# A change to a kernel

A Trainium2 kernel in Tile for eight cores. Each change is traced through the code before it is run; then its result is given, and at the end why.

## The inputs

From the reference program:

~~~python
kernel_name = 'mk_adaln_d1_jaxref_r8_4522d5'
~~~

The reference program's inputs, by name, type and shape, before any split over the cores:

~~~text
L0_attn_x: bfloat16 [4, 512, 128]
L0_attn_Wq: bfloat16 [128, 128]
L0_attn_bq: bfloat16 [128]
L0_attn_Wk: bfloat16 [128, 128]
L0_attn_bk: bfloat16 [128]
L0_attn_Wv: bfloat16 [128, 128]
L0_attn_bv: bfloat16 [128]
L0_attn_Wo: bfloat16 [128, 128]
L0_attn_bo: bfloat16 [128]
L0_attn_gamma: bfloat16 [128]
L0_attn_beta: bfloat16 [128]
L0_ffn_gate_w: bfloat16 [128, 8]
L0_ffn_gate_b: bfloat16 [8]
L0_ffn_w1: bfloat16 [8, 128, 512]
L0_ffn_b1: bfloat16 [8, 512]
L0_ffn_w2: bfloat16 [8, 512, 128]
L0_ffn_b2: bfloat16 [8, 128]
L0_ffn_ln_g: bfloat16 [128]
L0_ffn_ln_b: bfloat16 [128]
L0_c: bfloat16 [4, 128]
L0_wmod: bfloat16 [128, 768]
~~~

## The kernel

This version passes the check below.

~~~python
import numpy as np
import ml_dtypes
from concourse import mybir
import concourse.bass as bass
import concourse.tile as tile
F = mybir.ActivationFunctionType
A = mybir.AluOpType
ET = mybir.EngineType
BF = mybir.dt.bfloat16
F32 = mybir.dt.float32
GROUPS = [list(range(8))]
EPS = 1e-5
TEMP = 0.9
SCALE = 1.0 / float(np.sqrt(8.0))
NEG = -1.0e37
def input_shard_spec():
    return {
        "L0_attn_x": (("core_a", "core_b"), None, None),
        "L0_c": (("core_a", "core_b"), None),
    }
def _consts():
    p = np.arange(128)
    ident = np.eye(128)
    ones_v = np.zeros((128, 4, 32))
    for v in range(4):
        ones_v[:, v, 8 * v : 8 * v + 8] = 1.0
    qmask = np.zeros((128, 4))
    for v in range(4):
        qmask[:, v] = (p // 8) % 4 == v
    ind = np.zeros((128, 4, 128))
    for c in range(4):
        ind[c, c] = ind[32 + c, c] = 1.0
    return np.concatenate([ident, qmask, ones_v.reshape(128, 128), ind.reshape(128, 512)], axis=1)
def _masks():
    p = np.arange(128)
    kc, kp = p // 64, p % 64
    q = np.arange(64)
    return np.stack([np.where(2 * kp[:, None] + kc[:, None] <= 2 * q[None, :] + par, 0.0, NEG) for par in range(2)])
def kernel(tc, ins, outs):
    nc = tc.nc
    x, out = ins["L0_attn_x"], outs[0]
    w1, w2 = ins["L0_ffn_w1"], ins["L0_ffn_w2"]
    P = 128
    cst_np = _consts().astype(ml_dtypes.bfloat16)
    NCST = cst_np.shape[1]
    cst_d = nc.inline_tensor(cst_np, name="cst")
    msk_d = nc.inline_tensor(_masks().astype(ml_dtypes.bfloat16), name="msk")
    idf_d = nc.inline_tensor(np.eye(128, dtype=np.float32), name="idf")
    with (
        tc.sbuf_pool(name="c", bufs=1) as cp,
        tc.sbuf_pool(name="wk", bufs=2) as wk,
        tc.sbuf_pool(name="big", bufs=3) as bp,
        tc.psum_pool(name="ps", bufs=1) as pp,
        tc.manual_schedule(engines={ET.PE, ET.Activation, ET.DVE, ET.Pool, ET.SP}),
    ):
        spare = []
        def ps_S():
            if spare:
                spare.append(spare.pop(0))
                return spare[-1]
            return pp.tile([P, 1024], F32, name="S", tag="S", bufs=2)
        def ps_m(shape, dt=F32, name="m"):
            return pp.tile(shape, dt, name=name, tag="m", bufs=2)
        held = []
        def ps_acc(i):
            return held[i] if held else pp.tile([P, 512], F32, name="po", tag=("O", "Sm")[i], bufs=1)
        def sb(shape, dt, name):
            return cp.tile(shape, dt, name=name)
        fin = [sb([P, 128], BF, f"fin{t}") for t in range(2)]
        every = [sb([P, 8, 128], BF, f"every{t}") for t in range(2)]
        xa = sb([P, 2, 256], BF, "xa")
        cst = sb([P, NCST], BF, "cst")
        ccol = sb([P, 1], BF, "ccol")
        bq = sb([P, 1], F32, "bq")
        mask = sb([P, 64], BF, "mask")
        wq, wkk, wv, wo = (sb([P, 128], BF, n) for n in ("wq", "wkk", "wv", "wo"))
        wmod = sb([P, 768], BF, "wmod")
        bv = sb([P, 128], BF, "bv")
        rows = sb([P, 4, 128], BF, "rows")
        bo = sb([1, 128], BF, "bo")
        gwf = sb([P, 8], F32, "gwf")
        gbr = sb([P, 8], F32, "gbr")
        b1t = sb([36, 4, 128], BF, "b1t")
        b2 = sb([8, 128], BF, "b2")
        w1s = sb([P, 8, 512], BF, "w1s")
        w2s = sb([P, 8, 4, 128], BF, "w2s")
        idf = sb([P, 128], F32, "idf")
        xo = sb([P, 2, 128], BF, "xo")
        def rowb(name):
            return ins[name][:].partition_broadcast(P)
        def colv(ap):
            return ap.rearrange("(p o) -> p o", o=1)
        nc.scalar.preload_act_table_set("natural_log_exp_and_others")
        nc.sync.dma_start(out=xa[:], in_=x[0].rearrange("(h p c) d -> p h (c d)", h=2, c=2))
        nc.scalar.dma_start(out=ccol[:], in_=colv(ins["L0_c"][0, :]))
        nc.scalar.dma_start(out=wmod[:], in_=ins["L0_wmod"][:, :])
        nc.scalar.dma_start(out=cst[:, 0:260], in_=cst_d[:, 0:260])
        pid_sp = nc.sync.partition_id()
        par_sp = pid_sp % 2
        nc.sync.dma_start(out=mask[:].unsqueeze(1), in_=msk_d.rearrange("r k q -> k r q")[:, bass.ds(par_sp, 1), :])
        nc.gpsimd.dma_start(out=wkk[:], in_=ins["L0_attn_Wk"][:, :])
        nc.gpsimd.dma_start(out=wq[:], in_=ins["L0_attn_Wq"][:, :])
        nc.gpsimd.dma_start(out=bq[:], in_=colv(ins["L0_attn_bq"][:]))
        nc.gpsimd.dma_start(out=wv[:], in_=ins["L0_attn_Wv"][:, :])
        nc.gpsimd.dma_start(out=bv[:], in_=rowb("L0_attn_bv"))
        nc.sync.dma_start(out=rows[:, 0, :], in_=rowb("L0_attn_gamma"))
        nc.sync.dma_start(out=rows[:, 1, :], in_=rowb("L0_attn_beta"))
        xv = x[0].rearrange("(t p r) d -> p t r d", t=2, r=2)
        nc.sync.dma_start(out=xo[:].unsqueeze(2), in_=xv[:, :, bass.ds(par_sp, 1), :])
        nc.sync.dma_start(out=wo[:], in_=ins["L0_attn_Wo"][:, :])
        nc.sync.dma_start(out=bo[:], in_=ins["L0_attn_bo"][:].rearrange("(o d) -> o d", o=1))
        nc.sync.dma_start(out=w1s[:], in_=w1[:, :, :].rearrange("e d f -> d e f"))
        nc.sync.dma_start(out=cst[0:36, 260:], in_=cst_d[0:36, 260:])
        b1v = ins["L0_ffn_b1"][:, :].rearrange("(g h) (c p) -> h c g p", h=2, c=4)
        for hh in range(2):
            nc.sync.dma_start(out=b1t[32 * hh : 32 * hh + 4], in_=b1v[hh])
        nc.sync.dma_start(out=idf[:], in_=idf_d[:, :])
        nc.sync.dma_start(out=b2[:], in_=ins["L0_ffn_b2"][:, :])
        nc.gpsimd.dma_start(out=gwf[:], in_=ins["L0_ffn_gate_w"][:, :])
        nc.gpsimd.dma_start(out=gbr[:], in_=rowb("L0_ffn_gate_b"))
        nc.sync.dma_start(out=rows[:, 2, :], in_=rowb("L0_ffn_ln_g"))
        nc.sync.dma_start(out=rows[:, 3, :], in_=rowb("L0_ffn_ln_b"))
        nc.sync.dma_start(out=w2s[:], in_=w2[:, :, :].rearrange("e (c p) d -> p e c d", c=4))
        ident = cst[:, 0:128]
        qmask = cst[:, 128:132]
        onesv = cst[:, 132:260].rearrange("p (v m) -> p v m", v=4)
        ind = cst[:, 260:772]
        dz = sb([P, 512], BF, "dz")
        nc.vector.memset(dz[:], 0.0)
        epst = sb([P, 1], F32, "epst")
        nc.vector.memset(epst[:], EPS)
        vz = sb([P, 4, 544], BF, "vz")
        nc.vector.memset(vz[:], 0.0)
        onec = sb([P, 1], BF, "onec")
        nc.vector.memset(onec[:], 1.0)
        sel = sb([16, 16, 128], F32, "sel")
        ones = sb([1, 128], BF, "ones")
        nc.vector.memset(ones[:], 1.0)
        zt = [sb([P, 128], BF, f"zt{t}") for t in range(2)]
        mhalf = sb([P, 2], F32, "mhalf")
        nc.vector.memset(mhalf[:], -0.5)
        warm = pp.tile([P, 512], F32, name="warm", tag="O", bufs=1)
        def dummy(n):
            for _ in range(n):
                nc.tensor.matmul(warm[:], dz[:, 0:128], dz[:], start=True, stop=True)
        pid_pe = nc.tensor.partition_id()
        par_pe = pid_pe % 2
        dummy(6)
        def ln_stats(src, n, tag):
            st = wk.tile([P, n, 6], F32, name="st" + tag)
            for i in range(n):
                nc.vector.bn_stats(st[:, i, :], src(i))
            return st
        def ln_aggr(st, n, tag):
            mv = wk.tile([P, n, 2], F32, name="mv" + tag)
            for i in range(n):
                nc.vector.bn_aggr(mv[:, i, :], st[:, i, :])
            return mv
        def ln_rows(src, n, tag):
            return ln_aggr(ln_stats(src, n, tag), n, tag)
        def rstd_act(mv, n, tag):
            ln = wk.tile([P, n], F32, name="ln" + tag)
            rs = wk.tile([P, n], F32, name="rs" + tag)
            nc.scalar.activation(ln[:], mv[:, :, 1], F.Ln, bias=epst[:])
            nc.scalar.activation(rs[:], ln[:], F.Exp, scale=-0.5)
            return rs
        def rstd_pool(mv, n, tag):
            rs = wk.tile([P, n], F32, name="rs" + tag)
            ve = wk.tile([P, n], F32, name="ve" + tag)
            nc.vector.tensor_scalar(ve[:], mv[:, :, 1], EPS, None, op0=A.add)
            nc.gpsimd.tensor_tensor(rs[:], ve[:], mhalf[:, 0:n], op=A.pow)
            return rs
        hT = sb([P, 2, 2, 2, 64], BF, "hT")
        kT = sb([P, 2, 2, 128], BF, "kT")
        qT = sb([P, 4, 2, 128], BF, "qT")
        cf = sb([P, 4], F32, "cf")
        silu = sb([P, 1], BF, "silu")
        modc = sb([P, 4], F32, "modc")
        pm = ps_m([P, 4], name="pm")
        sa, ca1, sbc, cb1 = (modc[:, i : i + 1] for i in range(4))
        def xrow(h):
            return lambda i: xa[:, h, 128 * i : 128 * i + 128]
        def z_op(z, h, mv, rs):
            for i in range(2):
                nc.vector.tensor_scalar(z[:, i, :], xrow(h)(i), mv[:, i, 0:1], rs[:, i : i + 1], op0=A.subtract, op1=A.mult)
        nc.scalar.activation(cf[:, 0:1], ccol[:], F.Exp, scale=-1.0)
        mv0 = ln_rows(xrow(0), 2, "a0")
        nc.vector.tensor_scalar(cf[:, 1:2], cf[:, 0:1], 1.0, None, op0=A.add)
        rs0 = rstd_act(mv0, 2, "a0")
        nc.vector.reciprocal(cf[:, 2:3], cf[:, 1:2])
        nc.vector.tensor_tensor(silu[:], ccol[:], cf[:, 2:3], op=A.mult)
        for i, ch in enumerate((0, 1, 3, 4)):
            nc.tensor.matmul(pm[:, i : i + 1], wmod[:, 128 * ch : 128 * ch + 128], silu[:], start=True, stop=True)
        z0 = wk.tile([P, 2, 128], BF, name="z")
        z_op(z0, 0, mv0, rs0)
        nc.vector.tensor_copy(modc[:, 0::2], pm[:, 0::2])
        nc.vector.tensor_scalar(modc[:, 1::2], pm[:, 1::2], 1.0, None, op0=A.add)
        def h_half(h, z):
            pt = ps_m([P, 2, 128], BF, name="pt")
            for i in range(2):
                nc.tensor.transpose(pt[:, i, :], z[:, i, :], ident)
            nc.vector.tensor_scalar(
                hT[:, h].rearrange("d j c i -> d c j i"), pt[:].rearrange("d c (j i) -> d c j i", j=2), ca1, sa, op0=A.mult, op1=A.add
            )
        def fill(ap, k, start=True):
            for i in range(k):
                nc.tensor.matmul(ap, dz[:, 0:128], dz[:, 0 : ap.shape[-1]], start=start and i == 0, stop=True, skip_group_check=True)
        def k_half(h, eng, k=0):
            pk = ps_m([P, 256], name="pk")
            fill(pk[:], k)
            nc.tensor.matmul(pk[:], wkk[:], hT[:, h].rearrange("d j c i -> d (j c i)"), start=True, stop=True)
            if eng == "act":
                nc.scalar.activation(kT[:, h].rearrange("d c p -> d (c p)"), pk[:], F.Copy)
            else:
                nc.vector.tensor_copy(kT[:, h].rearrange("d c p -> d (c p)"), pk[:])
        def q_half(h):
            pq = ps_m([P, 128], name="pq")
            hv = hT[:, h].rearrange("d j c i -> d j (c i)")
            nc.tensor.matmul(pq[:].rearrange("e (j i) -> e j i", j=2), wq[:], hv[:, :, bass.ds(par_pe * 64, 64)], start=True, stop=True)
            nc.vector.scalar_tensor_tensor(
                qT[:, :, h, :],
                pq[:].unsqueeze(1).to_broadcast([P, 4, 128]),
                bq[:],
                qmask.unsqueeze(2).to_broadcast([P, 4, 128]),
                op0=A.add,
                op1=A.mult,
            )
        def v_half(h):
            pv = ps_m([P, 2, 128], name="pv")
            for i in range(2):
                nc.tensor.matmul(pv[:, i, :], hT[:, h, i].rearrange("d c i -> d (c i)"), wv[:], start=True, stop=True)
            for i in range(2):
                dst = vz[:, 2 * h + i, :].rearrange("p (v x) -> p v x", x=136)[:, :, 0:128].rearrange("p v (g m) -> p v g m", g=4)[:, :, :, 0:8]
                nc.vector.tensor_tensor(
                    dst,
                    pv[:, i, :].rearrange("p (g v d) -> p v g d", g=4, v=4),
                    bv[:].rearrange("p (g v d) -> p v g d", g=4, v=4),
                    op=A.add,
                )
        vzm = vz[:, :, 0:512].rearrange("p j (v g m) -> p j v g m", v=4, g=4)
        st1 = wk.tile([P, 2, 6], F32, name="sta1")
        nc.vector.bn_stats(st1[:, 0, :], xrow(1)(0))
        h_half(0, z0)
        dummy(1)
        nc.vector.bn_stats(st1[:, 1, :], xrow(1)(1))
        mv1 = ln_aggr(st1, 2, "a1")
        k_half(0, "act")
        q_half(0)
        steps = [(t, j, gp) for t in range(2) for j in range(2 + 2 * t) for gp in range(2)]
        S_of, P_of, O_of = {}, {}, {}
        def width(t, j):
            return 64 if j == 2 * t + 1 else 128
        def alloc_S(n):
            t, j, gp = steps[n]
            w = width(t, j)
            diag = j >= 2 * t
            S = ps_S()
            if w == 128:
                Sv = S[:].rearrange("k (g v q) -> k g v q", g=2, v=4)
            else:
                Sv = S[:].rearrange("k (g x) -> k g x", g=2)[:, :, 0:256].rearrange("k g (v q) -> k g v q", v=4)
            if diag:
                for g2 in range(2):
                    nc.tensor.matmul(
                        Sv[:, g2, :, 0:64], ident, mask[:].unsqueeze(1).to_broadcast([P, 4, 64]), start=True, stop=False, skip_group_check=True
                    )
            S_of[n] = Sv
        def emit_S(n):
            t, j, gp = steps[n]
            w = width(t, j)
            q0 = 128 - w
            diag = j >= 2 * t
            if n not in S_of:
                alloc_S(n)
            Sv = S_of[n]
            for g2 in range(2):
                g = 2 * gp + g2
                lh = kT[32 * g : 32 * g + 32, j // 2, j % 2, :]
                nc.tensor.matmul(Sv[:, g2], lh, qT[32 * g : 32 * g + 32, :, t, q0:], start=not diag, stop=True, skip_group_check=True)
        def emit_exp(n):
            t, j, gp = steps[n]
            w = width(t, j)
            pT = bp.tile([P, 2, 4, w], BF, name="pT", tag=f"pT{w}", bufs=4)
            nc.scalar.activation(pT[:], S_of.pop(n), F.Exp, scale=SCALE)
            P_of[n] = pT
        def emit_PV(t, j, n, k):
            w = width(t, j)
            q0 = 128 - w
            if j == 0:
                O_of[t] = (ps_acc(0), ps_acc(1))
            po, psm = O_of[t]
            pts = [P_of.pop(n - 1), P_of.pop(n)]
            fill(psm[:, 128:512], k, j == 0)
            last = j == 2 * t + 1
            for v in range(4):
                st = j == 0 and v == 0
                en = last and v == 3
                for g in range(4):
                    nc.tensor.matmul(
                        po[32 * g : 32 * g + 32, q0:128], vzm[:, j, v, g, :], pts[g // 2][:, g % 2, v, :], start=st, stop=en, skip_group_check=True
                    )
                for g in range(4):
                    nc.tensor.matmul(
                        psm[32 * g : 32 * g + 32, q0:128], onesv[:, v, :], pts[g // 2][:, g % 2, v, :], start=st, stop=en, skip_group_check=True
                    )
        G1 = sb([P, 128], F32, "G1")
        B1 = sb([P, 128], F32, "B1")
        G3 = sb([P, 128], F32, "G3")
        B3 = sb([P, 128], F32, "B3")
        xb = sb([P, 2, 128], F32, "xb")
        x1 = sb([P, 2, 128], F32, "x1")
        x1b = sb([P, 2, 128], F32, "x1b")
        pg = sb([P, 2, 8], F32, "pg")
        pgT = sb([8, 2, 128], BF, "pgT")
        acc = [sb([P, 128], F32, f"acc{t}") for t in range(2)]
        sg = sb([P, 2, 128], F32, "sg")
        gg = sb([P, 2, 128], F32, "gg")
        gr = sb([P, 2, 128], F32, "gr")
        silub = sb([P, 128], BF, "silub")
        silo = sb([P, 128], BF, "silo")
        def mod_rows_a():
            nc.gpsimd.tensor_tensor(cf[:, 3:4], ccol[:], cf[:, 2:3], op=A.mult)
            nc.gpsimd.tensor_copy(silub[:], cf[:, 3:4].to_broadcast([P, 128]))
            nc.gpsimd.tensor_tensor(silo[:], cf[:, 3:4].to_broadcast([P, 128]), silub[:], op=A.subtract)
        def mod_rows_b():
            pr = ps_m([P, 2, 128], name="pr")
            for i, ch in enumerate((2, 5)):
                nc.tensor.matmul(pr[:, i, :], silub[:], wmod[:, 128 * ch : 128 * ch + 128], start=True, stop=False)
                nc.tensor.matmul(pr[:, i, :], silo[:], wmod[:, 128 * ch : 128 * ch + 128], start=False, stop=True)
            nc.vector.tensor_copy(gr[:], pr[:])
        def clamp(i):
            g, s_, o = gr[:, i, :], sg[:, i, :], gg[:, i, :]
            nc.gpsimd.tensor_scalar(s_, g, 0.0, 2.0, op0=A.is_ge, op1=A.mult)
            nc.gpsimd.tensor_scalar(s_, s_, 1.0, None, op0=A.subtract)
            nc.gpsimd.tensor_tensor(o, g, s_, op=A.mult)
            nc.gpsimd.tensor_scalar(o, o, 0.25, None, op0=A.max)
            nc.gpsimd.tensor_tensor(o, o, s_, op=A.mult)
        def mod_rows_c():
            clamp(0)
            nc.gpsimd.tensor_tensor(G1[:], gg[:, 0, :], rows[:, 0, :], op=A.mult)
            nc.gpsimd.tensor_tensor(B1[:], gg[:, 0, :], rows[:, 1, :], op=A.mult)
            for t in range(2):
                nc.gpsimd.tensor_tensor(xb[:, t, :], xo[:, t, :], B1[:], op=A.add)
        def mod_rows_d():
            clamp(1)
            nc.gpsimd.tensor_tensor(G3[:], gg[:, 1, :], rows[:, 2, :], op=A.mult)
            nc.gpsimd.tensor_tensor(B3[:], gg[:, 1, :], rows[:, 3, :], op=A.mult)
        rr = [sb([P, 128], F32, f"rr{t}") for t in range(2)]
        py_of, oT_of = {}, {}
        def norm(t, hi):
            po, psm = O_of[t]
            if not hi:
                oT_of[t] = wk.tile([P, 128], BF, name="oT")
            c0, c1 = (64, 128) if hi else (0, 64)
            nc.vector.reciprocal(rr[t][:, c0:c1], psm[:, c0:c1])
            nc.vector.tensor_tensor(oT_of[t][:, c0:c1], po[:, c0:c1], rr[t][:, c0:c1], op=A.mult)
        lgs = [sb([P, 8], F32, f"lg{t}") for t in range(2)]
        nbs = [sb([P, 1], F32, f"nb{t}") for t in range(2)]
        def post(t):
            norm(t, True)
            yield
            py = ps_m([P, 128], name="py")
            nc.tensor.matmul(py[:], ones[:], bo[:], start=True, stop=False)
            nc.tensor.matmul(py[:], oT_of[t][:], wo[:], start=False, stop=True)
            yield
            mv = ln_rows(lambda i: py[:], 1, "y")
            rs = rstd_pool(mv, 1, "y")
            ty = wk.tile([P, 128], F32, name="ty")
            nc.vector.scalar_tensor_tensor(ty[:], py[:], mv[:, 0, 0:1], G1[:], op0=A.subtract, op1=A.mult)
            yield
            nc.vector.scalar_tensor_tensor(x1[:, t, :], ty[:], rs[:], xb[:, t, :], op0=A.mult, op1=A.add)
            mv = ln_rows(lambda i: x1[:, t, :], 1, "x")
            rs = rstd_pool(mv, 1, "x")
            yield
            z2 = wk.tile([P, 128], F32, name="z2")
            nc.vector.tensor_scalar(z2[:], x1[:, t, :], mv[:, 0, 0:1], rs[:], op0=A.subtract, op1=A.mult)
            yield
            pz = ps_m([P, 128], name="pz")
            nc.tensor.transpose(pz[:], z2[:], idf[:])
            yield
            nc.vector.tensor_scalar(zt[t][:], pz[:], cb1, sbc, op0=A.mult, op1=A.add)
            h2 = wk.tile([P, 128], F32, name="h2")
            nc.vector.tensor_scalar(h2[:], pz[:], cb1, sbc, op0=A.mult, op1=A.add)
            yield
            pl = ps_m([P, 8], name="pl")
            nc.tensor.matmul(pl[:], h2[:], gwf[:], start=True, stop=True)
            yield
            lg, nb = lgs[t], nbs[t]
            nc.vector.tensor_tensor(lg[:], pl[:], gbr[:], op=A.add)
            top = wk.tile([P, 8], F32, name="top")
            nc.vector.max(top[:], lg[:])
            th = wk.tile([P, 8], F32, name="th")
            nc.vector.tensor_scalar(nb[:], top[:, 0:1], top[:, 1:2], -0.5 / TEMP, op0=A.add, op1=A.mult)
            yield
            nc.scalar.activation(th[:], lg[:], F.Tanh, bias=nb[:], scale=1.0 / TEMP)
            yield
            nc.vector.tensor_scalar(th[:], th[:], 0.5, 0.5, op0=A.mult, op1=A.add)
            nc.vector.scalar_tensor_tensor(pg[:, t, :], lg[:], top[:, 1:2], th[:], op0=A.is_ge, op1=A.mult)
            ppg = ps_m([8, 128], name="ppg")
            nc.tensor.transpose(ppg[:], pg[:, t, :], idf[:])
            yield
            nc.vector.tensor_copy(pgT[:, t, :], ppg[:])
            pb = ps_m([P, 128], name="pb")
            nc.tensor.matmul(pb[:], pgT[:, t, :], b2[:], start=True, stop=True)
            yield
            nc.vector.tensor_tensor(acc[t][:], pb[:], acc[t][:], op=A.add)
        H_of, G_of, Y_of, T_of, A_of = {}, {}, {}, {}, {}
        def ffn1(t, ep):
            S = ps_S()
            Sv = S[:].rearrange("f (e c q) -> f e c q", e=2, c=4)
            for e2 in range(2):
                r0 = 32 * e2
                nc.tensor.matmul(
                    Sv[:, e2].rearrange("f c q -> f (c q)"), b1t[r0 : r0 + 4, ep, :], ind[r0 : r0 + 4, :], start=True, stop=False, skip_group_check=True
                )
            for e2 in range(2):
                e = 2 * ep + e2
                for c in range(4):
                    nc.tensor.matmul(
                        Sv[:, e2, c, :], w1s[:, e, 128 * c : 128 * c + 128], zt[t][:], start=False, stop=True, skip_group_check=True
                    )
            H_of[t, ep] = Sv
            T_of[t, ep] = S
        def gelu(t, ep):
            G = bp.tile([P, 2, 4, 128], BF, name="G", tag="G", bufs=3)
            Sv = H_of.pop((t, ep))
            if (t, ep) == (1, 3):
                for e2 in range(2):
                    nc.scalar.activation(G[:, e2], Sv[:, e2], F.Gelu)
            else:
                nc.scalar.activation(G[:], Sv, F.Gelu)
            G_of[t, ep] = G
        def ffn2(t, ep):
            G = G_of.pop((t, ep))
            pfa = ps_acc(ep % 2)
            pf = pfa[:, 0:256].rearrange("p (e d) -> p e d", e=2)
            A_of[ep % 2] = pfa
            for e2 in range(2):
                e = 2 * ep + e2
                for c in range(4):
                    nc.tensor.matmul(pf[:, e2, :], G[:, e2, c, :], w2s[:, e, c, :], start=c == 0, stop=c == 3)
            Y_of[t, ep] = pf
        def combine(t, ep):
            pf = Y_of.pop((t, ep))
            for e2 in range(2):
                e = 2 * ep + e2
                if e == 0:
                    nc.vector.tensor_scalar(acc[t][:], pf[:, e2, :], pg[:, t, e : e + 1], None, op0=A.mult)
                else:
                    nc.vector.scalar_tensor_tensor(acc[t][:], pf[:, e2, :], pg[:, t, e : e + 1], acc[t][:], op0=A.mult, op1=A.add)
        def finish(t):
            mv = ln_rows(lambda i: acc[t][:], 1, "f")
            rs = rstd_pool(mv, 1, "f")
            tf = wk.tile([P, 128], F32, name="tf")
            nc.vector.scalar_tensor_tensor(tf[:], acc[t][:], mv[:, 0, 0:1], G3[:], op0=A.subtract, op1=A.mult)
            nc.vector.scalar_tensor_tensor(fin[t][:], tf[:], rs[:], x1b[:, t, :], op0=A.mult, op1=A.add)
        ov = out[:, :, :].rearrange("b (t p r) d -> t p b (r d)", t=2, r=2)
        def gather(t):
            with tc.collective(replica_groups=GROUPS, shared_outs=[every[t][:]], sems=1, stream=t) as cc:
                cc.remote_dma_broadcast_einops(every[t][:], fin[t][:], remote_sem=cc.sems[0], repeat="R p f -> S p R f")
                cc.wait_inc(cc.sems[0], 16, acquire=[every[t][:]])
            nc.sync.dma_start(out=ov[t], in_=every[t][:].rearrange("p (b r) d -> p b (r d)", b=4))
        okt = [sb([P, 2, 128], BF, f"ok{t}") for t in range(2)]
        flag = sb([1, 1], mybir.dt.int32, "flag")
        def check_rows(t):
            nc.gpsimd.tensor_scalar(okt[t][:, 0, :], rr[t][:], 1e-30, None, op0=A.is_ge)
            nc.gpsimd.tensor_scalar(okt[t][:, 1, :], rr[t][:], 1e30, None, op0=A.is_le)
        def check_sum():
            pc = ps_m([1, 128], name="pc")
            for i in range(4):
                nc.tensor.matmul(pc[:], onec[:], okt[i // 2][:, i % 2, :], start=i == 0, stop=i == 3)
            nc.vector.tensor_reduce(flag[:], pc[:], axis=mybir.AxisListType.X, op=A.min)
        def exact_attention(t):
            mx = cp.tile([P, 16], F32, name="mx", tag="mx", bufs=1)
            nc.vector.memset(mx[:], NEG)
            own = [n for n in range(len(steps)) if steps[n][0] == t]
            for n in own:
                _, j, gp = steps[n]
                w = width(t, j)
                emit_S(n)
                Sv = S_of.pop(n)
                sc = cp.tile([P, 2, 4, 128], F32, name="sc", tag="sc", bufs=1)
                if w < 128:
                    nc.vector.memset(sc[:], NEG)
                nc.vector.tensor_copy(sc[:, :, :, 128 - w :], Sv)
                for g2 in range(2):
                    pq = ps_m([P, 4, 128], name="pq")
                    for v in range(4):
                        nc.tensor.transpose(pq[:, v, :], sc[:, g2, v, :], idf[:])
                    m4 = wk.tile([P, 4], F32, name="m4")
                    nc.vector.tensor_reduce(m4[:], pq[:], axis=mybir.AxisListType.X, op=A.max)
                    mh = mx[:, 8 * gp + 4 * g2 : 8 * gp + 4 * g2 + 4]
                    nc.vector.tensor_tensor(mh, mh, m4[:], op=A.max)
            nc.vector.tensor_scalar(mx[:], mx[:], -1.0, None, op0=A.mult)
            pq = ps_m([16, 128], name="pq")
            nc.tensor.transpose(pq[:], mx[:], idf[:])
            mxT = cp.tile([16, 128], F32, name="mxT", tag="mxT", bufs=1)
            nc.vector.tensor_copy(mxT[:], pq[:])
            for n in own:
                _, j, gp = steps[n]
                q0 = 128 - width(t, j)
                emit_S(n)
                for i in range(8):
                    h = 8 * gp + i
                    nc.tensor.matmul(
                        S_of[n][:, i // 4, i % 4, :], sel[:, h, :], mxT[:, q0:], start=False, stop=True, skip_group_check=True
                    )
                emit_exp(n)
                if gp == 1:
                    emit_PV(t, j, n, 0)
            norm(t, False)
        gens = {}
        def adv(t, k=1):
            if t not in gens:
                gens[t] = post(t)
            for _ in range(k):
                next(gens[t], None)
        def x1b_op(t):
            nc.gpsimd.tensor_tensor(x1b[:, t, :], x1[:, t, :], B3[:], op=A.add)
        def hook(n):
            if n == 0:
                q_half(1)
                mod_rows_b()
            elif n == 1:
                pass
            elif n == 2:
                norm(0, False)
                k_half(1, "dve")
            elif n == 3:
                mod_rows_c()
            elif n == 4:
                adv(0)
                v_half(1)
            elif n == 5:
                adv(0)
                adv(0)
            elif n == 6:
                adv(0)
            elif n == 7:
                adv(0)
                mod_rows_d()
            elif n == 8:
                adv(0)
                adv(0)
            elif n == 9:
                adv(0)
                norm(1, False)
                check_rows(0)
            elif n == 10:
                ffn1(0, 0)
            elif n == 11:
                adv(1)
                adv(0)
        ve1 = wk.tile([P, 2], F32, name="ve1")
        rs1 = wk.tile([P, 2], F32, name="rs1")
        nc.gpsimd.tensor_scalar(ve1[:], mv1[:, :, 1], EPS, None, op0=A.add)
        nc.gpsimd.tensor_tensor(rs1[:], ve1[:], mhalf[:], op=A.pow)
        mod_rows_a()
        alloc_S(0)
        v_half(0)
        emit_S(0)
        alloc_S(1)
        emit_S(1)
        dummy(1)
        z1 = wk.tile([P, 2, 128], BF, name="z")
        z_op(z1, 1, mv1, rs1)
        h_half(1, z1)
        FILL = {1: 1, 3: 1, 5: 0, 7: 0, 9: 0, 11: 0}
        for n, (t, j, gp) in enumerate(steps):
            emit_exp(n)
            if n + 2 < len(steps):
                emit_S(n + 2)
            if gp == 1:
                emit_PV(t, j, n, FILL[n])
            hook(n)
        nc.scalar.preload_act_table_set("gelu_and_others")
        ffn1(0, 1)
        adv(1)
        adv(1)
        check_rows(1)
        x1b_op(0)
        gelu(0, 0)
        adv(0)
        ffn1(0, 2)
        ffn2(0, 0)
        adv(0)
        adv(1)
        gelu(0, 1)
        ffn1(0, 3)
        combine(0, 0)
        ffn2(0, 1)
        adv(1)
        adv(1)
        adv(0)
        adv(1)
        combine(0, 1)
        gelu(0, 2)
        ffn1(1, 0)
        ffn2(0, 2)
        adv(1)
        adv(0)
        combine(0, 2)
        gelu(0, 3)
        ffn1(1, 1)
        adv(1)
        ffn2(0, 3)
        check_sum()
        combine(0, 3)
        flag_v = nc.values_load(flag[0:1, 0:1], engines=(ET.PE, ET.Activation, ET.DVE, ET.Pool, ET.SP), min_val=0, max_val=512)
        spare.extend(T_of[1, ep] for ep in range(2))
        held.extend(A_of[i] for i in range(2))
        def ffn_tail():
            gelu(1, 0)
            adv(1)
            ffn1(1, 2)
            ffn2(1, 0)
            adv(1)
            finish(0)
            x1b_op(1)
            gelu(1, 1)
            combine(1, 0)
            ffn1(1, 3)
            ffn2(1, 1)
            adv(1)
            gelu(1, 2)
            combine(1, 1)
            ffn2(1, 2)
            adv(1)
            gelu(1, 3)
            combine(1, 2)
            ffn2(1, 3)
        with tc.If(flag_v >= 512, preferred_fallthrough_block=True) as cmp:
            state = dict(H_of)
            ffn_tail()
        with cmp.Else():
            H_of.update(state)
            nc.scalar.preload_act_table_set("natural_log_exp_and_others")
            for h in range(16):
                nc.vector.tensor_copy(sel[:, h, :], idf[0:16, h : h + 1].to_broadcast([16, 128]))
            for t in range(2):
                exact_attention(t)
                gens[t] = post(t)
                adv(t, 8)
                if t == 0:
                    nc.scalar.preload_act_table_set("gelu_and_others")
                    x1b_op(0)
                    adv(0, 3)
                    for ep in range(4):
                        ffn1(0, ep)
                        gelu(0, ep)
                        ffn2(0, ep)
                        combine(0, ep)
                    adv(0, 9)
                    nc.scalar.preload_act_table_set("natural_log_exp_and_others")
            nc.scalar.preload_act_table_set("gelu_and_others")
            ffn1(1, 0)
            ffn1(1, 1)
            ffn_tail()
        gather(0)
        combine(1, 3)
        finish(1)
        gather(1)
~~~

## The check

Each version is built for the chip and then run in the instruction-level simulator with its race detector on. The run must end, and the outputs must be finite and agree with the reference within bounds. A version can fail by a data race, a semaphore race, a deadlock, NaN or inf, wrong values, a read of memory that it has not written, or a refusal by the build. The simulator fills memory that was never written with NaN and refuses most reads of bytes that still belong to an earlier tile. Tile gives a tile its slot at its first write; tiles of one tag take their slots in the order in which the code first writes them, while other ready work may be reordered; a deadlock over slots is found when the kernel is built.

## Change 1, to the kernel above

~~~diff
--- before.py
+++ after.py
@@ -629,7 +629,7 @@
             gelu(1, 3)
             combine(1, 2)
             ffn2(1, 3)
-        with tc.If(flag_v >= 512, preferred_fallthrough_block=True) as cmp:
+        with tc.If(flag_v >= 513, preferred_fallthrough_block=True) as cmp:
             state = dict(H_of)
             ffn_tail()
         with cmp.Else():
~~~

### Trace

1. The diff has one hunk. `with tc.If(flag_v >= 512, ...)` becomes `flag_v >= 513`. No tile, pool tag, PSUM bank, shape or semaphore is named by it. Only the choice between the fast body (`ffn_tail()`) and the `cmp.Else()` body changes.

2. Can `flag_v` reach 513? `check_rows` writes 0/1 into `okt[t][:, 0, :]` and `okt[t][:, 1, :]`, for t = 0, 1. `check_sum` sums four matmuls with `onec` over 128 partitions, so each column of `pc` is at most 4 × 128 = 512. `flag` is the minimum, and `values_load` declares `max_val=512`. The condition is therefore false on every run, and the Else body always executes. Whether the builder folds such a comparison is not shown. Either way the Else is what remains.

3. Python state on entering the Else. `state = dict(H_of)` holds (1,0) and (1,1), `H_of.update(state)` restores them, and `ffn1(1, 0)` and `ffn1(1, 1)` rewrite them. `gens[t] = post(t)` makes fresh generators. No missing key here.

4. Is the exact attention sound? For t = 0, own steps are n = 0..3 with j = 0 (w = 128) and j = 1 (w = 64). The first pass writes `Sv` with mask `start=True` and scores `start=not diag`; each g2 has its own 2 KiB bank. For w = 64, `sc` is set to NEG first and columns 64..127 are copied, so the transposes read written bytes. `mx` starts at NEG and takes maxima; `mxT` is its negated transpose. `sel[:, h, :]` is written from column h of `idf` before use. The second pass adds -max with `start=False` onto set bits, so exp stays at or below about 1. This closes finite.

5. PSUM holders: `spare` gives the two S tiles of `T_of[1, 0..1]`, and `held` gives the O and Sm tiles. `combine(0, 3)` reads Sm before the If, and `emit_PV` restarts with `st` true at j = 0, v = 0. `norm(t, False)` and `norm(t, True)` cover columns 0..63 and 64..127. This closes as well.

6. The segments of `post` are: 1 norm, 2 py, 3 ty, 4 x1, 5 z2, 6 pz, 7 zt and h2, 8 pl, 9 lg and nb, 10 Tanh, 11 `pg[:, t, :]` and ppg, 12 pb, 13 `acc` add. That is twelve yields and thirteen segments.

7. For t = 0 in the Else: `adv(t, 8)` runs 1..8, `adv(0, 3)` runs 9..11, so `pg[:, 0, :]` exists before `combine(0, ep)`. `adv(0, 9)` runs 12 and 13. Row block 0 is sound.

8. For t = 1, is the count the same as on the fast path? On the fast path, before the If: hook 11 gives 1, the pair after `ffn1(0, 1)` gives 3, the one after `ffn2(0, 0)` gives 4, the three around `adv(0)` give 7, the one after `ffn2(0, 2)` gives 8, and the one after `ffn1(1, 1)` gives 9. Inside `ffn_tail` there are two more before `combine(1, 0)`, reaching segment 11, then two more to 13.

9. In the Else, t = 1 gets `adv(t, 8)` only, and `if t == 0:` keeps the further advances from it. `ffn_tail` then runs segment 9 after `gelu(1, 0)` and segment 10 after `ffn2(1, 0)`. `combine(1, 0)` comes next, and its multiplier is `pg[:, t, e : e + 1]` with t = 1.

10. Who wrote `pg[:, 1, :]` by then? The only writer is segment 11. Before the If, t = 1 had reached segment 9; the fast path's segment 11 sits in the body that no longer runs; the Else's segment 11 comes after `ffn2(1, 1)`. `pg` is its own tile in a bufs=1 pool, so its second half is memory never written, which the simulator fills with NaN.

11. Consequence: `tensor_scalar(acc[1], pf, pg[:, 1, 0:1], op0=A.mult)` reads memory that nothing has written. Later combines add onto `acc[1]`, and `finish(1)` and `gather(1)` carry what comes of it to the output. Separately, segment 13 never runs for t = 1, so the `b2` term would be missing too.

12. Forecast: the Else is certain, and the read of `pg[:, 1, :]` before its writer is in program order on every schedule. It shows at `combine(1, 0)`; the likely report is NaN. The missing `b2` addition ranks second as a wrong value.

Verdict before the run: it produces NaN or inf (chance of passing: 4 in 100).

### Result

The version failed with a data race.

~~~text
concourse.bass_interp.WorkerRaceCondition: Worker process crashed during simulation: 1 (exit code 1), 2 (exit code 1), 3 (exit code 1), 4 (exit code 1), 5 (exit code 1), 6 (exit code 1), 7 (exit code 1), 8 (exit code 1)
Worker 1 raised bass_rust.PsumBankConflict: PSUM bank conflict (core 0): PE WRITE(S_746) and the earlier PE WRITE(S_746) both use PSUM bank 4, partitions 0-31, and nothing orders them: the earlier instruction is PE instruction #804 and engine PE is only synchronized with PE instructions through #796. PSUM collision: two Tensor Engine matmuls from different row tiles (stationary operands at SBUF partitions 32 and 0, tiling mode 32x128) write the same PSUM bank quadrant (partitions 0-127 and 0-127) without ordering. The PE array runs different row tiles of one tiling mode concurrently; on trn2 t [cut]
Prior Instruction I-1026 :  PE Matmult out=[dt.float32@S_746_set+512:[[1024, 128], [1, 512]]] in=[dt.bfloat16@qT_188_set+32768:[[1024, 32], [256, 4], [1, 128]], dt.bfloat16@kT_187_set+16384:[[512, 32], [1, 128]]] start_tensor_calc=False stop_tensor_calc=True tile_size=(32, 128) tile_position=(32, 0) ldweights=False  layer=timed_kernel
Current Instruction I-1031 :  PE Matmult out=[dt.float32@S_746_set+512:[[1024, 128], [1, 128]]] in=[dt.float32@mxT_1021_set:[[128, 16], [1, 128]], dt.float32@sel_170_set+512:[[2048, 16], [1, 128]]] start_tensor_calc=False stop_tensor_calc=True tile_size=(32, 128) tile_position=(0, 0)  layer=timed_kernel
Prior Instruction Traceback:
File "kernel.py", line 641, in kernel
exact_attention(t)
File "kernel.py", line 502, in exact_attention
emit_S(n)
File "kernel.py", line 279, in emit_S
nc.tensor.matmul(Sv[:, g2], lh, qT[32 * g : 32 * g + 32, :, t, q0:], start=not diag, stop=True, skip_group_check=True)
Current I
~~~

## Trying a fix

The PE score matmul I-1026 has stationary kT at partitions 32, so g = 1 in step n = 0. I-1031 has stationary sel at offset 512, so h = 4, from partition 0. Both run in 32x128 mode and write the second bank of S_746, with nothing ordering the two row tiles. The `flag_v >= 513` line made this Else run. Partition dimension 16 in `sel` and `mxT` selects row tile 0, while `emit_S` uses 32 * g. A repair must leave that mode: zero-padding the contraction to 128 covers every g and follows the mask and score pair that already passes. Step 10's missing segment is a separate fault: t = 1 stands at 8 before `ffn_tail`, which needs 9. One `adv(1)` supplies it. The message is cut after "on trn2 t".

~~~diff
--- before.py
+++ after.py
@@ -134,5 +134,5 @@
         onec = sb([P, 1], BF, "onec")
         nc.vector.memset(onec[:], 1.0)
-        sel = sb([16, 16, 128], F32, "sel")
+        sel = sb([P, 16, 128], F32, "sel")
         ones = sb([1, 128], BF, "ones")
         nc.vector.memset(ones[:], 1.0)
@@ -495,6 +495,7 @@
             pq = ps_m([16, 128], name="pq")
             nc.tensor.transpose(pq[:], mx[:], idf[:])
-            mxT = cp.tile([16, 128], F32, name="mxT", tag="mxT", bufs=1)
-            nc.vector.tensor_copy(mxT[:], pq[:])
+            mxT = cp.tile([P, 128], F32, name="mxT", tag="mxT", bufs=1)
+            nc.vector.memset(mxT[:], 0.0)
+            nc.vector.tensor_copy(mxT[0:16, :], pq[:])
             for n in own:
                 _, j, gp = steps[n]
@@ -637,5 +638,5 @@
             nc.scalar.preload_act_table_set("natural_log_exp_and_others")
             for h in range(16):
-                nc.vector.tensor_copy(sel[:, h, :], idf[0:16, h : h + 1].to_broadcast([16, 128]))
+                nc.vector.tensor_copy(sel[:, h, :], idf[:, h : h + 1].to_broadcast([P, 128]))
             for t in range(2):
                 exact_attention(t)
@@ -656,4 +657,5 @@
             ffn1(1, 0)
             ffn1(1, 1)
+            adv(1)
             ffn_tail()
         gather(0)
~~~

The maximum matmuls now contract over 128 partitions, rows 16 to 127 being zero on both sides, so sums stay equal and the mode differs from the scores' 32x128. The extra `adv(1)` puts segment 11 before `combine(1, 0)` and segment 13 inside `ffn_tail`. Space per partition is unchanged. The remaining risk is that the exact path has never run to its end, so a further fault or a precision miss could show; its banks and counts otherwise close. Chance of passing: 82 in 100.

The patched version passed the check.

The pass confirms that both mends together let the Else run to its end in the simulator, though not on a chip. The patch cures both faults. "must leave that mode" is too strong: operands placed at 32 * g would share the row tile. "Partition dimension 16" sets the 32-row mode; the start partition 0 selects the tile. No hunk was tested alone.

## Why change 1 failed

The Trainium skill's PSUM page gives the rule: different row tiles may not write one bank × quadrant at once, and software must keep them apart. It measured error 1004 at four or more columns; here there are 128. Four matmuls stand between the pair, so overlap on a chip is untested. Likely the base check never entered this Else. The second fault's rule: `pg[:, 1, :]` needs its writer before `combine(1, 0)`.

The trace in hindsight. Step 4 is false, and so is the ranking in step 12. Step 4 closed the second pass with "adds -max with `start=False` onto set bits" and "This closes finite", without asking whether anything orders the score matmul and the max matmul in one bank. It never compared the start partitions of the stationary operands. Step 5 checked who holds the PSUM tiles, not which row tile writes them.

On the ordinary path each bank of `Sv[:, g2]` gets one 32-row tile, after a 128-row `ident` matmul where the block is diagonal, and `ffn1` puts its two `b1t` row tiles in separate banks. The max matmul breaks that pattern for g = 1, 2, 3.

The counts of steps 6 to 9 hold, and step 10's unwritten `pg[:, 1, :]` is a real second fault in the code. The failed run did not show it, because the collision comes earlier in the Else. Step 12 was therefore wrong to rank it as the first report.

To carry over. When a change makes a previously skipped branch run, list for each PSUM bank the start partition and row count of every stationary operand written into it: two small-contraction matmuls from different row tiles of one mode that write the same bank and quadrant need ordering beyond their issue order.
